# A change to a kernel

A Trainium2 kernel in raw Bass. Each change is traced through the code before it is run; then its result is given, and at the end why.

## The inputs

From the reference program:

~~~python
kernel_name = 'mk_xattn_ffn_d1_seqx_r2_0e7031'
~~~

The reference program's inputs, by name, type and shape:

~~~text
x: float32 [16, 256, 512]
ctx_1024: float32 [16, 256, 512]
L0_xattn_wq: float32 [512, 512]
L0_xattn_wk: float32 [512, 512]
L0_xattn_wv: float32 [512, 512]
L0_xattn_wo_w: float32 [512, 512]
L0_xattn_wo_b: float32 [512]
L0_ffn_W_in: float32 [512, 2048]
L0_ffn_b_in: float32 [2048]
L0_ffn_W_out: float32 [2048, 512]
L0_ffn_b_out: float32 [512]
~~~

## The kernel

This version passes the check below. Parts that the changes do not touch are left out, as marked.

~~~python
from contextlib import ExitStack
import numpy as np
import concourse.bass as bass
from concourse import mybir
ACT = mybir.ActivationFunctionType
ALU = mybir.AluOpType
AX_X = mybir.AxisListType.X
F32 = mybir.dt.float32
F32R = mybir.dt.float32r
BF16 = mybir.dt.bfloat16
F16 = mybir.dt.float16
I32 = mybir.dt.int32
ABSMAX = bass.bass_isa.ReduceOp.absmax
P = 128
NB, S, D = 16, 256, 512
H, DK = 16, 32
FF = 2048
TOK = NB * S
KC = D // P
NC4 = H // KC
WINDOW = 128
STACK = P // DK
MROW = 3 * DK
VW = DK + 1
GW = NC4 * VW
FC = FF // P
# ... lines 27 to 30 left out
SPILT = NT - KEPT
# ... lines 32 to 41 left out
def constants():
    half = D // 2
# ... lines 44 to 55 left out
def build(nc, t):
# ... lines 57 to 66 left out
    with ExitStack() as ctx:
# ... lines 68 to 72 left out
        ident = sb("ident", [P, P])
# ... lines 74 to 83 left out
        w_hi, w_lo = {}, {}
# ... lines 85 to 91 left out
        q_st = sb("q_st", [P, H, S], F32R, pa)
        k_st = sb("k_st", [P, H, S], F32R, pa)
        stage = sb("stage", [P, 2, KC, S], F32, pa)
        part_hi = {n: sb(n + "_hi", [P, KC, S], F32R, pa) for n in ("q", "k")}
        part_lo = {n: sb(n + "_lo", [P, KC, S], F32R, pa) for n in ("q", "k")}
        v_sb = sb("v_sb", [P, 2, 2, H, VW], F32, pa)
        probs = sb("probs", [P, 4, 2, S], F32, pa)
        t_hi = sb("t_hi", [P, KC, S], F32R, pa)
        t_lo = sb("t_lo", [P, KC, S], F32R, pa)
        ctx_raw = sb("ctx_raw", [P, KC, S], F32, pa)
        cT_hi = sb("cT_hi", [P, KC, S], F32R, pa)
        cT_lo = sb("cT_lo", [P, KC, S], F32R, pa)
# ... lines 104 to 106 left out
        x_res = sb("x_res", [P, 2, D], F32, pa)
        rt = sb("rt", [P, 2, 2, S], F32, pa)
        roped = sb("roped", [P, KC, S], F32, pa)
# ... lines 110 to 112 left out
        neg_max = sb("neg_max", [P, 2, P], F32, pa)
# ... lines 114 to 146 left out
        bank = [ctx.enter_context(nc.psum_tensor(f"bank{i}", [P, 512], F32)) for i in range(8)]
        ring = bank[0:2]
        kv_bank = bank[2:4]
        q_bank = bank[4:6]
        pv_bank = bank[6:8]
        c_in, ident_in, b_out_in = sem("c_in"), sem("ident_in"), sem("b_out_in")
        w_in = {n: sem("in_" + n) for n in ("wk", "wq", "wv", "wo")}
        w_hi_done, w_lo_done, const_done, sel_done = sem("w_hi_done"), sem("w_lo_done"), sem("const_done"), sem("sel_done")
# ... lines 155 to 159 left out
        ot_mm, ot_hi, ot_lo = sem("ot_mm"), sem("ot_hi"), sem("ot_lo")
        c_hi, c_lo = sem("c_hi"), sem("c_lo")
        v_mm, o_mm, v_done = sem("v_mm"), sem("o_mm"), sem("v_done")
        qk_mm = {n: sem(n + "_mm") for n in ("q", "k")}
        rope_step = {n: sem(f"rope_{n}_step") for n in ("q", "k")}
        hi_done = {n: sem(n + "_hi_done") for n in ("q", "k")}
        lo_done = {n: sem(n + "_lo_done") for n in ("q", "k")}
        stage_in = {n: sem(n + "_stage_in") for n in ("q", "k")}
        stacked = {n: sem(n + "_stacked") for n in ("q", "k")}
        s_mm, max_done, msplit, mT_mm, mT_done = (sem(n) for n in ("s_mm", "max_done", "msplit", "mT_mm", "mT_done"))
        st_mm, exp_done, p_ready, pv_mm = sem("st_mm"), sem("exp_done"), sem("p_ready"), sem("pv_mm")
        rec_done, onorm = sem("rec_done"), sem("onorm")
        xres_b, res_done = sem("xres_b"), sem("res_done")
        wq_chain, wq_round, wt_mm, wt_done = sem("wq_chain"), sem("wq_round"), sem("wt_mm"), sem("wt_done")
# ... lines 174 to 189 left out
        ROPE_OPS = 6
# ... lines 191 to 193 left out
        STAGED = 16 * (STACK - 1)
        SLOT = {"k": 0, "q": 1}
        ORDER = [NC4 * c + i for i in range(NC4) for c in range(KC)]
# ... lines 197 to 204 left out
        def wait(e, s, value):
            if isinstance(value, int) and value <= 0:
                return
            e.wait_ge(s, value)
        def chain(e, s, base, separate=False):
            n = [0]
            def link(ins):
# ... lines 212 to 214 left out
                if separate:
                    apart(e)
            link.count = n
            return link
        def rsqrt_seed(dve, link, v, r):
            link(dve.tensor_scalar(r.bitcast(I32), v.bitcast(I32), 1, None, ALU.logical_shift_right))
            link(dve.tensor_scalar(r.bitcast(I32), r.bitcast(I32), -1.0, RSQRT_SEED, ALU.mult, ALU.add))
        def rsqrt(e, link, v, r, tmp):
            for _ in range(3):
                link(e.tensor_tensor(tmp, r, r, ALU.mult))
                link(e.tensor_tensor(tmp, tmp, v, ALU.mult))
                link(e.tensor_scalar(tmp, tmp, -0.5, 1.5, ALU.mult, ALU.add))
                link(e.tensor_tensor(r, r, tmp, ALU.mult))
        def apart(e):
            e.sem_inc(passed, 1)
        v_flat = v_sb[:].rearrange("p a b h e -> p (a b h e)")[:, 0:KC * D]
        weight_stage = {"wk": v_flat.rearrange("p (c e) -> p c e", c=KC),
                        "wq": probs[:].rearrange("p a k q -> p a (k q)"),
                        "wv": stage[:].rearrange("p n (c a) t -> p (n c) (a t)", c=2),
                        "wo": probs[:].rearrange("p a k q -> p a (k q)")}
        block = ctx.enter_context(nc.Block())
        @block.sync
# ... lines 237 to 243 stand in the diff
                sp.dma_start(x_ln[:], x_rows[bass.ds(j, 1)].rearrange("o p s d -> p (o s) d")).then_inc(xln_in, 16)
            def load_xres(j):
                wait(sp, x1_out, 16 * j)
                apart(sp)
                wait(sp, y2_done, 2 * j)
                sp.dma_start(x_res[:], x_rows[bass.ds(j, 1)].rearrange("o p s d -> p (o s) d")).then_inc(xres_in, 16)
            def store_x1(j):
                sp.wait_ge(res_done, 2 * j + 2)
                sp.dma_start(x1_rows[bass.ds(j, 1)].rearrange("o p s d -> p (o s) d"), x_res[:]).then_inc(x1_out, 16)
# ... lines 253 to 267 stand in the diff
            load_ctx(0)
            for n in ("wk", "wq", "wv"):
                sp.dma_start(weight_stage[n], wsrc[n]).then_inc(w_in[n], 16)
# ... lines 271 to 275 left out
            load_xln(1)
            load_ctx(1)
            load_win(0)
# ... lines 279 to 303 stand in the diff
                step(2 * i, True, True, True, True)
                step(2 * i + 1, True, True, True, True)
            for b in range(NB - 4, NB):
# ... lines 307 to 358 left out
        def _(pe):
            def split3(out, lhs, rhs, first, last):
                (l_hi, l_lo), (r_hi, r_lo) = lhs, rhs
                pe.matmul(out, l_hi, r_hi, start=first, stop=False)
                pe.matmul(out, l_hi, r_lo, start=False, stop=False)
                return pe.matmul(out, l_lo, r_hi, start=False, stop=last)
# ... lines 365 to 371 stand in the diff
            def o_transposes(j, s):
                if s == 0:
                    pe.wait_ge(onorm, NC4 * (j + 1))
                for c in range(KC):
                    mm = pe.transpose(pv_bank[s][:, c * P:(c + 1) * P], o_n[:, s, c].rearrange("p i d -> p (i d)"), ident[:])
                mm.then_inc(ot_mm, 1)
            def v_tile(j, s):
                pe.wait_ge(rope_step["k"], ROPE_OPS * (j + 1))
                for c in range(KC):
                    tok = slice(s * P, (s + 1) * P)
                    mm = split3(kv_bank[s][:], (cT_hi[:, c, tok], cT_lo[:, c, tok]),
                                (w_hi["wv"][:, c], w_lo["wv"][:, c]), c == 0, c == KC - 1)
# ... lines 384 to 395 stand in the diff
                dst = (kv_bank if which == "k" else q_bank)[half]
                w = "w" + which
                for a in range(2):
                    e = slice((2 * half + a) * P, (2 * half + a + 1) * P)
                    for c in range(KC):
# ... lines 401 to 416 stand in the diff
                        pe.wait_ge(stacked[name], NC4 * b + n // KC + 1)
                if n < 2:
                    wait(pe, exp_done, H * b)
                else:
                    pe.wait_ge(max_done, 2 * (H * b + n - 1))
                for qb in range(2):
# ... lines 423 to 434 stand in the diff
                    pe.wait_ge(mT_done, NC4 * b + n // KC + 1)
                if n < 2:
                    pe.wait_ge(max_done, 2 * H * (b + 1))
                else:
                    pe.wait_ge(exp_done, H * b + n - 1)
                for kb in range(2):
                    mm = pe.matmul(ring[n % 2][:, kb * S:(kb + 1) * S], k_st[:, ORDER[n], kb * P:(kb + 1) * P],
                                   q_st[:, ORDER[n]], start=True, stop=True)
                mm.then_inc(st_mm, 1)
            def weighted(b, par, n):
                i, c = n // KC, n % KC
# ... lines 446 to 454 stand in the diff
                    for kb in range(2):
                        mm = pe.matmul(pv_bank[i % 2][:, qb * GW + c * VW:qb * GW + (c + 1) * VW],
                                       probs[:, n % 4, kb, qb * P:(qb + 1) * P], v_sb[:, par, kb, ORDER[n]],
                                       start=kb == 0, stop=kb == 1)
                mm.then_inc(pv_mm, 1)
# ... lines 460 to 469 stand in the diff
            pe.wait_ge(ident_in, 16)
            pe.wait_ge(const_done, CONSTS)
            x_transposes(0, 0)
            x_transposes(0, 1)
            for i, which in enumerate(("k", "q")):
                pe.wait_ge(w_lo_done, i + 1)
                qk_tile(0, which, 0)
                qk_tile(0, which, 1)
            pe.wait_ge(w_lo_done, 3)
            v_tile(0, 0)
            v_tile(0, 1)
            pe.wait_ge(sel_done, 1)
# ... lines 482 to 520 stand in the diff
            def q_transposes(n, par):
                for u in range(SUB):
                    pe.wait_ge(z_round, SUB * n + u + 1)
# ... lines 524 to 526 left out
                    for c in range(KC):
                        mm = pe.transpose(bank[4 + c][:, u * P:(u + 1) * P], xq[:, par, u, c * P:(c + 1) * P], ident[:])
                mm.then_inc(qt_mm, 1)
            def hidden_chunk(n, par, f):
# ... lines 531 to 534 left out
                for c in range(KC):
                    for part in (qT_hi, qT_lo):
                        mm = pe.matmul(bank[f % 4][:], win_int[:, c, f * P:(f + 1) * P], part[:, par, c],
                                       start=c == 0 and part is qT_hi, stop=c == KC - 1 and part is qT_lo)
                mm.then_inc(h_mm, 1)
# ... lines 540 to 554 left out
            def tile_c(i, par):
                wait(pe, y_done, SUB * (i - 1))
                for f in range(FC):
                    pe.wait_ge(ghi_done, FC * i + f + 1)
                    pe.wait_ge(glo_done, FC * i + f + 1)
                    for u in range(SUB):
                        for part in (g_hi, g_lo):
                            mm = pe.matmul(bank[4 * par + u][:], part[:, f % 4, u * P:(u + 1) * P], wout_int[:, f],
                                           start=f == 0 and part is g_hi, stop=f == FC - 1 and part is g_lo)
                    mm.then_inc(y_mm, 1)
# ... lines 565 to 570 left out
        def _(act):
            def split_hi(which, j):
                act.wait_ge(rope_step[which], ROPE_OPS * (j + 1))
                wait(act, stage_in[which], STAGED * NC4 * j)
                act.copy(part_hi[which][:], roped[:]).then_inc(hi_done[which], 1)
            def ctx_hi(j):
                act.wait_ge(ctx_in, 16 * (j + 1))
                wait(act, v_mm, 2 * j)
                act.copy(cT_hi[:], ctx_raw[:]).then_inc(c_hi, 1)
            def norm1(j):
                act.wait_ge(ln1_chain, LN_SC * (j + 1))
                for s in range(2):
                    act.activation(x_ln[:, s], x_ln[:, s], ACT.Identity, bias=nmr[:, s:s + 1],
                                   scale=rstd[:, s:s + 1]).then_inc(ln1_norm, 1)
            def lead(src, s, done):
                act.copy(t_hi[:, :, s * P:(s + 1) * P], src[s][:].rearrange("p (c t) -> p c t", c=KC)).then_inc(done, 1)
            def xt_lead(j, s):
                act.wait_ge(xt_mm, 2 * j + s + 1)
                lead(q_bank, s, xt_hi)
            def ot_lead(j, s):
                act.wait_ge(ot_mm, 2 * j + s + 1)
                lead(pv_bank, s, ot_hi)
            def v_copy(j, par, s):
                act.wait_ge(v_mm, 2 * j + s + 1)
                act.copy(v_sb[:, par, s, :, 0:DK], kv_bank[s][:].rearrange("p (h d) -> p h d", h=H)).then_inc(v_done, 1)
            def centre(j, s):
                if s == 0:
                    act.wait_ge(ln2_chain, LN2_OPS * (j + 1) - 1)
                    wait(act, dmax_done, 2 * j)
                act.activation(rt[:, s].rearrange("p c t -> p (c t)"), x_res[:, s], ACT.Identity, bias=mv[:, 1, s, 0:1], scale=-1.0).then_inc(y2_done, 1)
# ... lines 601 to 611 stand in the diff
                act.activation(probs[:, n % 4].rearrange("p k q -> p (k q)"), ring[n % 2][:], ACT.Exp,
                               scale=SCORE_SCALE).then_inc(exp_done, 1)
            act.wait_ge(xln_in, 16)
            norm1(0)
            ctx_hi(0)
            xt_lead(0, 0)
            xt_lead(0, 1)
            def weight_hi(n):
                act.wait_ge(w_in[n], 16)
                act.copy(w_hi[n][:], weight_stage[n]).then_inc(w_hi_done, 1)
            for n in ("wk", "wq", "wv"):
                weight_hi(n)
            split_hi("k", 0)
            split_hi("q", 0)
            weight_hi("wo")
# ... lines 627 to 645 stand in the diff
                    ot_lead(b - 1, 1)
# ... lines 647 to 664 stand in the diff
            ot_lead(NB - 1, 0)
            ot_lead(NB - 1, 1)
            centre(NB - 1, 0)
            centre(NB - 1, 1)
            act.wait_ge(y2_done, 2 * NB)
            act.drain().then_inc(a_done, 1)
            act.wait_ge(a_done, 4)
# ... lines 672 to 678 left out
            def lead(n, par):
                act.wait_ge(qt_mm, n + 1)
                for c in range(KC):
                    act.copy(qT_hi[:, par, c], bank[4 + c][:]).then_inc(qt_hi, 1)
            def tile_b(n, par, spilt, more):
                for f in range(FC):
                    act.wait_ge(h_mm, FC * n + f + 1)
                    if spilt:
# ... lines 687 to 692 left out
                        dst = h_ring[:, f % 4]
                    else:
                        dst = h_kept[:, (n - SPILT) * FC + f]
                    act.activation(dst, bank[f % 4][:], ACT.Gelu, bias=b_in[:, f:f + 1],
# ... lines 697 to 717 left out
            def lead_c(i, f):
# ... lines 719 to 723 left out
                act.copy(g_hi[:, f % 4], h_int[:, f % 4]).then_inc(ghi_done, 1)
# ... lines 725 to 745 left out
        def _(dve):
            def moments(link, src, which):
                for s in range(2):
                    link(dve.bn_stats(bn[:, which, s], src[:, s]))
                for s in range(2):
                    apart(dve)
                    link(dve.bn_aggr(mv[:, which, s], bn[:, which, s]))
            def ln1_moments(j):
                dve.wait_ge(xln_in, 16 * (j + 1))
                wait(dve, ln1_chain, LN_SC * j)
                link = chain(dve, ln1_moment, LN_ST * j)
                moments(link, x_ln, 0)
                wait(dve, ln1_norm, 2 * j)
                apart(dve)
                link(dve.tensor_scalar(veps[:], mv[:, 0, :, 1], EPS, None, ALU.add))
                rsqrt_seed(dve, link, veps[:], rstd[:])
                assert link.count[0] == LN_ST
            def ln2_moments(j):
                dve.wait_ge(res_done, 2 * (j + 1))
                wait(dve, y2_done, 2 * j)
                link = chain(dve, ln2_chain, LN2_OPS * j)
                moments(link, x_res, 1)
                link(dve.tensor_copy(ln2_mv[:, bass.ds(2 * j, 2)], mv[:, 1]))
                assert link.count[0] == LN2_OPS
# ... lines 770 to 772 left out
                                  apply_absolute_value=True).then_inc(dmax_done, 1)
            def residual(j, s):
# ... lines 775 to 781 stand in the diff
                apart(dve)
                for qb in range(2):
                    sc = ring[n % 2][:, qb * S:(qb + 1) * S]
                    dve.tensor_tensor_reduce(sc, sc, mask[:, qb], 1.0, NEG, ALU.add, ALU.max,
                                             row_max[:, qb, h:h + 1]).then_inc(max_done, 1)
            def split_max(b):
                dve.wait_ge(max_done, 2 * H * (b + 1))
                dve.tensor_scalar(neg_max[:, :, MROW:MROW + H].bitcast(F32R), row_max[:], -1.0, None, ALU.mult).then_inc(msplit, 1)
# ... lines 790 to 800 stand in the diff
                cos, sin = rope[:, 0], rope[:, 1]
                s = rope_step[which]
# ... lines 803 to 812 stand in the diff
                dve.tensor_tensor(roped[:, 2 * half:2 * half + 2], rt[:, 0], rt[:, 1],
                                  (ALU.subtract, ALU.add)[half]).then_inc(s, 1)
                dve.wait_ge(s, base + 3)
            def rest(src, s, lead, count, done):
                dve.wait_ge(lead, count)
                tok = slice(s * P, (s + 1) * P)
                dve.tensor_tensor(t_lo[:, :, tok], src[s][:].rearrange("p (c t) -> p c t", c=KC),
                                  t_hi[:, :, tok].bitcast(F32), ALU.subtract).then_inc(done, 1)
            def xt_rest(j, s):
                rest(q_bank, s, xt_hi, 2 * j + s + 1, xt_lo)
            def ot_rest(j, s):
                rest(pv_bank, s, ot_hi, 2 * j + s + 1, ot_lo)
            def normalise(b, i):
                src = pv_bank[i % 2][:, 0:2 * GW].rearrange("p (q c e) -> p q c e", q=2, c=KC)
                dve.wait_ge(pv_mm, H * b + KC * (i + 1))
                wait(dve, onorm, NC4 * b + i)
                dve.reciprocal(o_rec[:], src[:, :, :, DK:VW]).then_inc(rec_done, 1)
                dve.wait_ge(rec_done, NC4 * b + i + 1)
                dve.tensor_tensor(o_n[:, :, :, i], src[:, :, :, 0:DK], o_rec[:].to_broadcast([P, 2, KC, DK]), ALU.mult).then_inc(onorm, 1)
            def quantise_win(b):
                dve.wait_ge(win_in, 16 * (b + 1))
                wait(dve, wq_round, 2 * b)
                link = chain(dve, wq_chain, WQ_OPS * b)
                link(dve.tensor_reduce(w_s[:, 0:1], w_raw[:], AX_X, ALU.max, apply_absolute_value=True))
                link(dve.tensor_scalar(w_s[:, 1:2], w_s[:, 0:1], QMIN, None, ALU.max))
                link(dve.reciprocal(w_s[:, 2:3], w_s[:, 1:2]))
                link(dve.tensor_scalar(w_s[:, 3:4], w_s[:, 2:3], 127.0, None, ALU.mult))
                link(dve.tensor_copy(win_amax[:, bass.ds(b, 1)], w_s[:, 1:2]))
                assert link.count[0] == WQ_OPS
            ln1_moments(0)
            dve.memset(neg_max[:], 0.0).then_inc(const_done, 1)
            dve.memset(magic_c[:], MAGIC).then_inc(const_done, 1)
            dve.wait_ge(ident_in, 16)
            dve.tensor_copy(ident_b[:], ident[:]).then_inc(const_done, 1)
            dve.wait_ge(const_done, CONSTS)
            def weight_lo(i, n):
                dve.wait_ge(w_hi_done, i + 1)
                dve.tensor_tensor(w_lo[n][:], weight_stage[n], w_hi[n][:].bitcast(F32), ALU.subtract).then_inc(w_lo_done, 1)
            xt_rest(0, 0)
            xt_rest(0, 1)
            for i, n in enumerate(("wk", "wq", "wv")):
                weight_lo(i, n)
            dve.wait_ge(w_lo_done, 1)
            dve.memset(v_sb[:, :, :, :, DK:VW], 1.0).then_inc(ones_done, 1)
            dve.wait_ge(c_in, 16 * TABLES)
            for which in ("k", "q"):
                rotate(0, which, 0)
# ... lines 860 to 880 stand in the diff
                        for work in between[n // 2]:
# ... lines 882 to 902 stand in the diff
            ot_rest(NB - 1, 0)
            ot_rest(NB - 1, 1)
# ... lines 905 to 908 left out
            link(dve.tensor_scalar(veps2[:], ln2_mv[:, :, 1], EPS, None, ALU.add))
# ... lines 910 to 929 left out
            def round_tile(n, par):
                for u in range(SUB):
                    dve.wait_ge(z_done, SUB * n + u + 1)
                    dve.tensor_scalar(xq[:, par, u], xq[:, par, u], MAGIC, MAGIC, ALU.add, ALU.subtract).then_inc(z_round, 1)
            def rest(n, par):
                for c in range(KC):
                    dve.wait_ge(qt_hi, KC * n + c + 1)
                    dve.tensor_tensor(qT_lo[:, par, c], bank[4 + c][:], qT_hi[:, par, c], ALU.subtract).then_inc(qt_lo, 1)
            def quantise_wout(j, par):
# ... lines 939 to 948 left out
                link(dve.tensor_scalar(wo_raw[:, par], wo_raw[:, par], s[:, 3:4], MAGIC, ALU.mult, ALU.add))
                link(dve.tensor_scalar(wout_int[:, bass.ds(j, 1)].rearrange("p o d -> p (o d)"), wo_raw[:, par], MAGIC,
                                       wout_pow[:, col], ALU.subtract, ALU.mult))
                assert link.count[0] == WO_OPS
# ... lines 953 to 986 left out
            def integers(i, f):
                dve.wait_ge(hint_done, FC * i + f + 1)
                dve.tensor_scalar(h_int[:, f % 4], h_int[:, f % 4], MAGIC, wout_man[:, f:f + 1],
                                  ALU.subtract, ALU.mult).then_inc(g_done, 1)
            def result(i, par):
                dve.wait_ge(y_mm, FC * (i + 1))
                dve.wait_ge(xc_b, SUB * (i + 1))
                for u in range(SUB):
# ... lines 995 to 998 left out
                    dve.scalar_tensor_tensor(out=o_out[:, u % 2], in0=bank[4 * par + u][:], scalar=tiny[:, 6:7],
                                             in1=xq[:, par, u], op0=ALU.mult, op1=ALU.add).then_inc(y_done, 1)
            def tile_c(i, par, has_last):
                for f in range(FC):
                    integers(i, f)
                    dve.wait_ge(ghi_done, FC * i + f + 1)
                    dve.tensor_tensor(g_lo[:, f % 4], h_int[:, f % 4], g_hi[:, f % 4], ALU.subtract).then_inc(glo_done, 1)
# ... lines 1006 to 1010 left out
                tile_c(2 * i, 0, True)
                tile_c(2 * i + 1, 1, True)
# ... lines 1013 to 1024 stand in the diff
                    pool.tensor_tensor(x_res[:, s], x_res[:, s], wo_b[:], ALU.add).then_inc(xres_b, 1)
            def ln1_scale(j):
                pool.wait_ge(ln1_moment, LN_ST * (j + 1))
                link = chain(pool, ln1_chain, LN_SC * j, separate=True)
                apart(pool)
                rsqrt(pool, link, veps[:], rstd[:], nt_t[:])
                link(pool.tensor_tensor(nmr[:], mv[:, 0, :, 0], rstd[:], ALU.mult))
                link(pool.tensor_scalar(nmr[:], nmr[:], -1.0, None, ALU.mult))
                assert link.count[0] == LN_SC
            def round_win(b):
                pool.wait_ge(wq_chain, WQ_OPS * (b + 1))
                wait(pool, wt_mm, b)
                apart(pool)
                pool.tensor_scalar(w_raw[:], w_raw[:], w_s[:, 3:4], MAGIC, ALU.mult, ALU.add).then_inc(wq_round, 1)
                pool.wait_ge(wq_round, 2 * b + 1)
                apart(pool)
                pool.tensor_scalar(w_q[:], w_raw[:], MAGIC, None, ALU.subtract).then_inc(wq_round, 1)
            def band(b, n):
                pool.wait_ge(exp_done, H * b + n + 1)
                apart(pool)
                lower, upper = probs[:, n % 4, 0, P:2 * P], probs[:, n % 4, 1, 0:P]
                pool.affine_select(out=lower, in_=lower, compare_op=ALU.is_ge, fill=0.0, base=0,
                                   pattern=[[-1, P]], channel_multiplier=1).then_inc(p_ready, 1)
# ... lines 1048 to 1076 stand in the diff
            pool.drain().then_inc(a_done, 1)
            pool.wait_ge(a_done, 4)
            pool.wait_ge(bset, 1)
# ... lines 1080 to 1083 left out
            def bias_tile(i, par):
                pool.wait_ge(xc_in[par], 8 * i + (16 if par == 0 else 8))
                for u in range(SUB):
                    pool.tensor_tensor(xq[:, par, u], xq[:, par, u], b_out[:], ALU.add).then_inc(xc_b, 1)
# ... lines 1088 to 1090 left out
_WEIGHTS = {"wq": "L0_xattn_wq", "wk": "L0_xattn_wk", "wv": "L0_xattn_wv", "wo": "L0_xattn_wo_w"}
def kernel(**inputs):
# ... lines 1093 to 1095 left out
    arrays = {"x": a["x"].reshape(TOK, D), "ctxT": a["ctx_1024"].reshape(TOK, D).T}
# ... lines 1097 to 1108 left out
    t["out"] = nc.dram_tensor("out_0", (TOK, D), F32, kind="ExternalOutput").ap()
    build(nc, t)
    r = _run(nc, [{"in_" + n: v for n, v in arrays.items()}], core_ids=[0])
    return r.results[0]["out_0"].reshape(NB, S, D)
~~~

## The check

Each version is built for the chip and then run in the instruction-level simulator with its race detector on. The run must end, and the outputs must be finite and agree with the reference within bounds. A version can fail by a data race, a semaphore race, a deadlock, NaN or inf, wrong values, a read of memory that it has not written, or a refusal by the build. The simulator fills memory that was never written with NaN and refuses most reads of bytes that still belong to an earlier tile. The race detector takes semaphore waits and drains, with what follows from them, as order. Queue order serves between TensorE's matmuls and transposes, except in the row-tile case below; on another engine it does not order a compute instruction's write after an earlier compute instruction's read, whatever the distance. It also counts as data races, when nothing orders them, two engines on one PSUM bank and 32-partition quadrant, reads included; two matmuls from different row tiles of one tiling mode into one bank and quadrant; and two Pool instructions in which different Q7 cores both read or both write the same 16 partitions, the cores being counted from each operand's start partition. A wait on an engine's compute instruction covers its earlier compute instructions. Most reads of SBUF or PSUM bytes last written under another tensor's name are refused, padding included.

## Change 1, to the kernel above

~~~diff
--- before.py
+++ after.py
@@ -237,7 +237,7 @@
         def _(sp):
             def load_ctx(j):
                 wait(sp, c_hi, j)
-                wait(sp, c_lo, j)
+                wait(sp, c_lo, 2 * j)
                 sp.dma_start(ctx_raw[:], ctx_cols[:, :, bass.ds(j * S, S)]).then_inc(ctx_in, 16)
             def load_xln(j):
                 wait(sp, xt_mm, 2 * j)
@@ -253,15 +253,14 @@
             def load_win(j):
                 wait(sp, wq_round, 2 * j)
                 sp.dma_start(w_raw[:], win_rows[bass.ds(j, 1)].rearrange("o p d -> p (o d)")).then_inc(win_in, 16)
-            def stage_group(j, i):
+            def stage_group(n, j, i):
                 rows = slice(DK * i, DK * (i + 1))
-                for n, blocks in (("k", (part_hi, part_lo, part_hi)), ("q", (part_hi, part_hi, part_lo))):
-                    if i == 0:
-                        sp.wait_ge(lo_done[n], j + 1)
-                        apart(sp)
-                    wait(sp, stacked[n], NC4 * j + i)
-                    for r, part in enumerate(blocks):
-                        sp.dma_start(stage[DK * r:DK * (r + 1), SLOT[n]], part[n][rows].bitcast(F32)).then_inc(stage_in[n], 16)
+                if i == 0:
+                    sp.wait_ge(lo_done[n], 2 * (j + 1))
+                    apart(sp)
+                wait(sp, stacked[n], NC4 * j + i)
+                for r, part in enumerate({"k": (part_hi, part_lo, part_hi), "q": (part_hi, part_hi, part_lo)}[n]):
+                    sp.dma_start(stage[DK * r:DK * (r + 1), SLOT[n]], part[n][rows].bitcast(F32)).then_inc(stage_in[n], 16)
             wsrc = {n: t[n].rearrange("(c p) e -> p c e", p=P) for n in ("wk", "wq", "wv", "wo")}
             load_xln(0)
             sp.dma_start(ident[:], t["c_ident"]).then_inc(ident_in, 16)
@@ -279,25 +278,33 @@
             sp.wait_ge(w_lo_done, 2)
             sp.dma_start(weight_stage["wo"], wsrc["wo"]).then_inc(w_in["wo"], 16)
             sp.wait_ge(w_lo_done, 3)
-            stage_group(0, 0)
-            stage_group(0, 1)
+            stage_group("k", 0, 0)
+            stage_group("q", 0, 0)
+            stage_group("k", 0, 1)
+            stage_group("q", 0, 1)
             load_ctx(2)
+            stage_group("k", 0, 2)
+            stage_group("k", 0, 3)
             def step(b, has_o, has_proj, has_xt, has_next):
-                stage_group(b, 2)
+                stage_group("q", b, 2)
                 if has_o:
                     load_xres(b - 1)
+                stage_group("q", b, 3)
                 if has_xt:
                     load_xln(b + 2)
-                stage_group(b, 3)
+                if has_proj:
+                    stage_group("k", b + 1, 0)
+                    stage_group("k", b + 1, 1)
+                    stage_group("q", b + 1, 0)
+                    stage_group("k", b + 1, 2)
                 if has_next:
                     load_ctx(b + 3)
                 if has_proj:
-                    stage_group(b + 1, 0)
+                    stage_group("q", b + 1, 1)
+                    stage_group("k", b + 1, 3)
+                    load_win(b + 1)
                 if has_o:
                     store_x1(b - 1)
-                if has_proj:
-                    stage_group(b + 1, 1)
-                    load_win(b + 1)
             step(0, False, True, True, True)
             step(1, True, True, True, True)
             with sp.Fori(1, NB // 2 - 2) as i:
@@ -365,7 +372,8 @@
             def x_transposes(j, s):
                 if s == 0:
                     pe.wait_ge(ln1_norm, 2 * j + 2)
-                wait(pe, rope_step["q"], ROPE_OPS * j)
+                    wait(pe, wt_done, j - 1)
+                    wait(pe, rope_step["q"], ROPE_OPS * j)
                 for c in range(KC):
                     mm = pe.transpose(q_bank[s][:, c * P:(c + 1) * P], x_ln[:, s, c * P:(c + 1) * P], ident[:])
                 mm.then_inc(xt_mm, 1)
@@ -384,12 +392,11 @@
                 mm.then_inc(v_mm, 1)
             def qk_tile(j, which, half):
                 src = (t_hi, t_lo) if which == "q" else (cT_hi, cT_lo)
-                if which == "k" and half == 0:
-                    pe.wait_ge(c_hi, j + 1)
-                    pe.wait_ge(c_lo, j + 1)
-                    wait(pe, mT_done, NC4 * (j - 1))
-                elif which == "k":
-                    wait(pe, wt_done, j - 1)
+                if which == "k":
+                    if half == 0:
+                        pe.wait_ge(c_hi, j + 1)
+                        pe.wait_ge(c_lo, 2 * (j + 1))
+                    wait(pe, res_done, 2 * (j - 2) + half - 1)
                 elif half == 0:
                     pe.wait_ge(xt_hi, 2 * j + 2)
                     pe.wait_ge(xt_lo, 2 * j + 2)
@@ -401,16 +408,25 @@
                         mm = split3(dst[:, a * S:(a + 1) * S], (w_hi[w][:, c, e], w_lo[w][:, c, e]),
                                     (src[0][:, c], src[1][:, c]), c == 0, c == KC - 1)
                 mm.then_inc(qk_mm[which], 1)
-            def o_tile(j, s):
-                if s == 0:
-                    pe.wait_ge(ot_hi, 2 * (j + 1))
-                    pe.wait_ge(ot_lo, 2 * (j + 1))
-                    pe.wait_ge(w_lo_done, 4)
-                for c in range(KC):
+            def o_products(j, has_proj):
+                for s in range(2):
                     tok = slice(s * P, (s + 1) * P)
-                    mm = split3(pv_bank[s][:], (t_hi[:, c, tok], t_lo[:, c, tok]),
-                                (w_hi["wo"][:, c], w_lo["wo"][:, c]), c == 0, c == KC - 1)
-                mm.then_inc(o_mm, 1)
+                    if s == 0:
+                        pe.wait_ge(ot_hi, 2 * (j + 1))
+                        pe.wait_ge(ot_lo, 2 * (j + 1))
+                        pe.wait_ge(w_lo_done, 4)
+                    if has_proj:
+                        pe.wait_ge(v_done, 2 * (j + 2) + s + 1)
+                    else:
+                        pe.wait_ge(res_done, 2 * j)
+                    for c in range(KC):
+                        parts = ((t_hi, "hi"), (t_hi, "lo"), (t_lo, "hi"))
+                        for m, (part, w) in enumerate(parts):
+                            mm = pe.matmul(kv_bank[s][:], part[:, c, tok], (w_hi if w == "hi" else w_lo)["wo"][:, c],
+                                           start=c == 0 and m == 0, stop=c == KC - 1 and m == 2)
+                            if c == KC - 1 and m == 2:
+                                mm.then_inc(o_mm, 1)
+                            yield
             def scores(b, n):
                 if n % KC == 0:
                     for name in ("k", "q"):
@@ -423,12 +439,11 @@
                     mm = pe.matmul(ring[n % 2][:, qb * S:(qb + 1) * S], q_st[0:MROW, ORDER[n], qb * P:(qb + 1) * P],
                                    k_st[0:MROW, ORDER[n]], start=True, stop=True)
                 mm.then_inc(s_mm, 1)
-            def max_transposes(b, has_proj):
+            def max_transposes(b):
                 pe.wait_ge(msplit, 2 * (b + 1))
-                if has_proj:
-                    pe.wait_ge(v_done, 2 * b + 3)
+                wait(pe, ot_lo, 2 * b)
                 for qb in range(2):
-                    mm = pe.transpose(kv_bank[0][:, qb * P:(qb + 1) * P], neg_max[:, qb], ident[:])
+                    mm = pe.transpose(pv_bank[1][:, qb * P:(qb + 1) * P], neg_max[:, qb], ident[:])
                 mm.then_inc(mT_mm, 1)
             def scores_t(b, n):
                 if n % KC == 0:
@@ -446,9 +461,9 @@
                 pe.wait_ge(p_ready, 2 * (H * b + n + 1))
                 if n == 0:
                     pe.wait_ge(v_done, 2 * (b + 1))
-                    wait(pe, res_done, 2 * b - 1)
+                    wait(pe, ot_lo, 2 * b - 1)
                 elif n == KC:
-                    wait(pe, res_done, 2 * b)
+                    pe.wait_ge(mT_done, NC4 * (b + 1))
                 elif c == 0:
                     pe.wait_ge(onorm, NC4 * b + i - 1)
                 for qb in range(2):
@@ -460,10 +475,10 @@
             def w_transposes(b, has_proj):
                 pe.wait_ge(wq_round, 2 * (b + 1))
                 if has_proj:
-                    pe.wait_ge(v_done, 2 * b + 4)
+                    pe.wait_ge(rope_step["q"], ROPE_OPS * (b + 2))
                 else:
                     pe.wait_ge(wt_done, b)
-                dst = kv_bank[1][:].bitcast(BF16)
+                dst = q_bank[0][:].bitcast(BF16)
                 for c in range(KC):
                     mm = pe.transpose(dst[:, c * P:(c + 1) * P], w_q[:, c * P:(c + 1) * P], ident_b[:])
                 mm.then_inc(wt_mm, 1)
@@ -482,39 +497,40 @@
             pe.wait_ge(ones_done, 1)
             LAG = 3
             def step(b, par, has_c, has_o, has_proj, has_xt):
-                tiles = []
-                if has_proj:
-                    tiles += [lambda: (x_transposes(b + 1, 0), x_transposes(b + 1, 1), qk_tile(b + 1, "k", 0)),
-                              lambda: qk_tile(b + 1, "k", 1),
-                              lambda: qk_tile(b + 1, "q", 0), lambda: qk_tile(b + 1, "q", 1)]
+                tiles = [[] for _ in range(H // 2)]
+                if has_proj:
+                    tiles[0] += [lambda: qk_tile(b + 1, "k", 0)]
+                    tiles[1] += [lambda: qk_tile(b + 1, "k", 1), lambda: x_transposes(b + 1, 0), lambda: x_transposes(b + 1, 1)]
                 if has_o:
-                    tiles += [lambda: (o_transposes(b - 1, 0), o_transposes(b - 1, 1))]
-                if has_proj:
-                    tiles += [lambda: v_tile(b + 1, 0), lambda: v_tile(b + 1, 1)]
-                n = 0
-                for tile in tiles:
-                    for _ in range(2):
-                        scores(b, n)
-                        n += 1
-                    tile()
-                while n < H:
+                    tiles[2] += [lambda: o_transposes(b - 1, 0), lambda: o_transposes(b - 1, 1)]
+                if has_proj:
+                    tiles[3] += [lambda: qk_tile(b + 1, "q", 0)]
+                    tiles[4] += [lambda: qk_tile(b + 1, "q", 1)]
+                    tiles[6] += [lambda: v_tile(b + 1, 0)]
+                    tiles[7] += [lambda: v_tile(b + 1, 1)]
+                for n in range(H):
                     scores(b, n)
-                    n += 1
-                if has_o:
-                    o_tile(b - 1, 0)
-                    o_tile(b - 1, 1)
-                max_transposes(b, has_proj)
+                    if n % 2:
+                        for tile in tiles[n // 2]:
+                            tile()
+                max_transposes(b)
+                heavy = o_products(b - 1, has_proj) if has_o else iter(())
+                for _ in range(5):
+                    next(heavy, None)
                 for n in range(H + LAG):
                     if n < H:
                         scores_t(b, n)
+                    for _ in range(1 + (n % 4 == 0)):
+                        next(heavy, None)
                     if n >= LAG:
                         weighted(b, par, n - LAG)
+                assert next(heavy, "none") == "none"
                 w_transposes(b, has_proj)
             steps(pe, step)
             o_transposes(NB - 1, 0)
             o_transposes(NB - 1, 1)
-            o_tile(NB - 1, 0)
-            o_tile(NB - 1, 1)
+            for _ in o_products(NB - 1, False):
+                pass
             pe.wait_ge(res_done, 2 * NB)
             pe.drain().then_inc(a_done, 1)
             pe.wait_ge(a_done, 4)
@@ -601,11 +617,11 @@
             def max_copy(b, i):
                 act.wait_ge(mT_mm, b + 1)
                 act.copy(q_st[MROW:P, i::NC4, :],
-                         kv_bank[0][MROW:P, 0:S].rearrange("p (o t) -> p o t", o=1).to_broadcast([P - MROW, KC, S])).then_inc(mT_done, 1)
-            def stack_late(j, i):
-                for n, st in (("k", k_st), ("q", q_st)):
-                    act.wait_ge(stage_in[n], STAGED * (NC4 * j + i + 1))
-                    act.copy(st[0:MROW, i::NC4, :], stage[0:MROW, SLOT[n]]).then_inc(stacked[n], 1)
+                         pv_bank[1][MROW:P, 0:S].rearrange("p (o t) -> p o t", o=1).to_broadcast([P - MROW, KC, S])).then_inc(mT_done, 1)
+            def stack_q(j, i):
+                act.wait_ge(stage_in["q"], STAGED * (NC4 * j + i + 1))
+                wait(act, st_mm, H * (j - 1) + KC * (i + 1))
+                act.copy(q_st[0:MROW, i::NC4, :], stage[0:MROW, SLOT["q"]]).then_inc(stacked["q"], 1)
             def softmax_exp(b, n):
                 act.wait_ge(st_mm, H * b + n + 1)
                 wait(act, pv_mm, H * b + n - 3)
@@ -627,19 +643,19 @@
             v_copy(0, 0, 0)
             v_copy(0, 0, 1)
             ctx_hi(1)
-            norm1(1)
+            stack_q(0, 0)
+            stack_q(0, 1)
             def step(b, par, has_c, has_o, has_proj, has_xt):
+                stack_q(b, 2)
                 if has_c:
                     centre(b - 2, 0)
                     centre(b - 2, 1)
                 if has_proj:
+                    norm1(b + 1)
+                stack_q(b, 3)
+                if has_proj:
                     xt_lead(b + 1, 0)
                     xt_lead(b + 1, 1)
-                stack_late(b, 2)
-                if has_xt:
-                    norm1(b + 2)
-                stack_late(b, 3)
-                if has_proj:
                     split_hi("k", b + 1)
                 if has_o:
                     ot_lead(b - 1, 0)
@@ -647,18 +663,20 @@
                 if has_proj:
                     v_copy(b + 1, 1 - par, 0)
                     v_copy(b + 1, 1 - par, 1)
-                if has_xt:
-                    ctx_hi(b + 2)
-                if has_proj:
-                    split_hi("q", b + 1)
                 max_copy(b, 0)
                 for n in range(H):
                     softmax_exp(b, n)
                     if n in (1, 3, 5):
                         max_copy(b, (n + 1) // 2)
+                    if n == 4 and has_proj:
+                        split_hi("q", b + 1)
+                    if n == 8 and has_xt:
+                        ctx_hi(b + 2)
+                    if n in (12, 14) and has_proj:
+                        stack_q(b + 1, (n - 12) // 2)
                 act.wait_ge(wt_mm, b + 1)
                 act.copy(win_int[:, :, bass.ds(b * P, P)],
-                         kv_bank[1][:].bitcast(BF16)[:, 0:D].rearrange("p (c f) -> p c f", c=KC)).then_inc(wt_done, 1)
+                         q_bank[0][:].bitcast(BF16)[:, 0:D].rearrange("p (c f) -> p c f", c=KC)).then_inc(wt_done, 1)
             steps(act, step)
             centre(NB - 2, 0)
             centre(NB - 2, 1)
@@ -775,7 +793,7 @@
                 dve.wait_ge(o_mm, 2 * j + s + 1)
                 if s == 0:
                     dve.wait_ge(xres_b, 2 * (j + 1))
-                dve.tensor_tensor(x_res[:, s], pv_bank[s][:], x_res[:, s], ALU.add).then_inc(res_done, 1)
+                dve.tensor_tensor(x_res[:, s], kv_bank[s][:], x_res[:, s], ALU.add).then_inc(res_done, 1)
             def row_maxima(b, n):
                 h = ORDER[n]
                 dve.wait_ge(s_mm, H * b + n + 1)
@@ -790,11 +808,10 @@
                 dve.wait_ge(msplit, 2 * b + 1)
                 dve.scalar_tensor_tensor(out=neg_max[:, :, MROW + H:P].bitcast(F32R), in0=row_max[:], scalar=-1.0,
                                          in1=neg_max[:, :, MROW:MROW + H], op0=ALU.mult, op1=ALU.subtract).then_inc(msplit, 1)
-            def stack_early(j, i):
-                for n, st in (("k", k_st), ("q", q_st)):
-                    dve.wait_ge(stage_in[n], STAGED * (NC4 * j + i + 1))
-                    wait(dve, st_mm, H * (j - 1) + KC * (i + 1))
-                    dve.tensor_copy(st[0:MROW, i::NC4, :], stage[0:MROW, SLOT[n]]).then_inc(stacked[n], 1)
+            def stack_k(j, i):
+                dve.wait_ge(stage_in["k"], STAGED * (NC4 * j + i + 1))
+                wait(dve, st_mm, H * (j - 1) + KC * (i + 1))
+                dve.tensor_copy(k_st[0:MROW, i::NC4, :], stage[0:MROW, SLOT["k"]]).then_inc(stacked["k"], 1)
             def rotate(j, which, half):
                 base = ROPE_OPS * j + 3 * half
                 a, b = (z[:].rearrange("p (c s) -> p c s", c=2) for z in (q_bank if which == "q" else kv_bank))
@@ -803,10 +820,10 @@
                 if half == 0:
                     dve.wait_ge(qk_mm[which], 2 * (j + 1))
                     if which == "k":
-                        wait(dve, lo_done["q"], j)
+                        wait(dve, lo_done["q"], 2 * j)
                         wait(dve, dmax_done, 2 * (j - 2))
                     else:
-                        dve.wait_ge(lo_done["k"], j + 1)
+                        dve.wait_ge(lo_done["k"], 2 * (j + 1))
                 dve.tensor_tensor(rt[:, 0], a, (cos, sin)[half], ALU.mult).then_inc(s, 1)
                 dve.tensor_tensor(rt[:, 1], b, (sin, cos)[half], ALU.mult).then_inc(s, 1)
                 dve.wait_ge(s, base + 2)
@@ -860,21 +877,18 @@
                 rotate(0, which, 1)
             weight_lo(3, "wo")
             ln1_moments(1)
-            stack_early(0, 0)
-            stack_early(0, 1)
+            for i in range(NC4):
+                stack_k(0, i)
             def step(b, par, has_c, has_o, has_proj, has_xt):
                 between = {p: [] for p in range(H // 2)}
-                if has_proj:
-                    between[0] += [lambda: xt_rest(b + 1, 0), lambda: xt_rest(b + 1, 1)]
                 if has_c:
                     between[0] += [lambda: largest(b - 2, 0), lambda: largest(b - 2, 1)]
-                if has_xt:
-                    between[1] += [lambda: ln1_moments(b + 2)]
-                if has_proj:
-                    for p, which, half in ((2, "k", 0), (3, "k", 1), (6, "q", 0)):
-                        between[p] += [lambda which=which, half=half: rotate(b + 1, which, half)]
+                if has_proj:
+                    between[1] += [lambda: rotate(b + 1, "k", 0)]
+                    between[2] += [lambda: xt_rest(b + 1, 0), lambda: xt_rest(b + 1, 1)]
+                    between[3] += [lambda: rotate(b + 1, "k", 1)]
                 if has_o:
-                    between[5] += [lambda: ot_rest(b - 1, 0), lambda: ot_rest(b - 1, 1)]
+                    between[6] += [lambda: ot_rest(b - 1, 0), lambda: ot_rest(b - 1, 1)]
                 for n in range(H):
                     row_maxima(b, n)
                     if n % 2:
@@ -882,21 +896,27 @@
                             work()
                 split_max(b)
                 if has_proj:
+                    rotate(b + 1, "q", 0)
                     rotate(b + 1, "q", 1)
+                    stack_k(b + 1, 0)
+                quantise_win(b)
+                normalise(b, 0)
+                if has_xt:
+                    ln1_moments(b + 2)
+                if has_proj:
+                    stack_k(b + 1, 1)
                 if has_o:
                     residual(b - 1, 0)
+                normalise(b, 1)
+                if has_proj:
+                    stack_k(b + 1, 2)
+                normalise(b, 2)
+                if has_o:
                     residual(b - 1, 1)
-                quantise_win(b)
-                normalise(b, 0)
-                if has_o:
                     ln2_moments(b - 1)
-                if has_proj:
-                    stack_early(b + 1, 0)
-                normalise(b, 1)
-                normalise(b, 2)
                 normalise(b, 3)
                 if has_proj:
-                    stack_early(b + 1, 1)
+                    stack_k(b + 1, 3)
             steps(dve, step)
             largest(NB - 2, 0)
             largest(NB - 2, 1)
@@ -1013,12 +1033,16 @@
             result(NT - 1, 1)
         @block.gpsimd
         def _(pool):
-            def split_lo(which, j):
-                pool.wait_ge(hi_done[which], j + 1)
-                pool.tensor_tensor(part_lo[which][:], roped[:], part_hi[which][:].bitcast(F32), ALU.subtract).then_inc(lo_done[which], 1)
-            def ctx_lo(j):
-                pool.wait_ge(c_hi, j + 1)
-                pool.tensor_tensor(cT_lo[:], ctx_raw[:], cT_hi[:].bitcast(F32), ALU.subtract).then_inc(c_lo, 1)
+            def split_lo(which, j, half):
+                c = slice(2 * half, 2 * half + 2)
+                if half == 0:
+                    pool.wait_ge(hi_done[which], j + 1)
+                pool.tensor_tensor(part_lo[which][:, c], roped[:, c], part_hi[which][:, c].bitcast(F32), ALU.subtract).then_inc(lo_done[which], 1)
+            def ctx_lo(j, half):
+                c = slice(2 * half, 2 * half + 2)
+                if half == 0:
+                    pool.wait_ge(c_hi, j + 1)
+                pool.tensor_tensor(cT_lo[:, c], ctx_raw[:, c], cT_hi[:, c].bitcast(F32), ALU.subtract).then_inc(c_lo, 1)
             def bias_x(j):
                 pool.wait_ge(xres_in, 16 * (j + 1))
                 for s in range(2):
@@ -1048,29 +1072,32 @@
                 pool.affine_select(out=upper, in_=upper, compare_op=ALU.is_ge, fill=0.0, base=0,
                                    pattern=[[1, P]], channel_multiplier=-1).then_inc(p_ready, 1)
             ln1_scale(0)
-            ctx_lo(0)
+            ctx_lo(0, 0)
+            ctx_lo(0, 1)
             pool.wait_ge(c_in, 16 * TABLES)
-            pool.wait_ge(c_lo, 1)
+            pool.wait_ge(c_lo, 2)
             pool.tensor_copy(k_st[MROW:P], sel[MROW:P].rearrange("p (h o) -> p h o", o=1).to_broadcast([P - MROW, H, S])).then_inc(sel_done, 1)
             pool.wait_ge(sel_done, 1)
-            split_lo("k", 0)
-            split_lo("q", 0)
-            ctx_lo(1)
-            ln1_scale(1)
+            for which in ("k", "q"):
+                split_lo(which, 0, 0)
+                split_lo(which, 0, 1)
+            ctx_lo(1, 0)
+            ctx_lo(1, 1)
             def step(b, par, has_c, has_o, has_proj, has_xt):
+                if has_proj:
+                    ln1_scale(b + 1)
                 if has_o:
                     bias_x(b - 1)
-                if has_xt:
-                    ln1_scale(b + 2)
-                if has_proj:
-                    split_lo("k", b + 1)
-                if has_xt:
-                    ctx_lo(b + 2)
-                if has_proj:
-                    split_lo("q", b + 1)
+                if has_proj:
+                    split_lo("k", b + 1, 0)
+                    split_lo("k", b + 1, 1)
                 for n in range(H):
                     band(b, n)
-                    if n == 8:
+                    if n in (5, 6) and has_proj:
+                        split_lo("q", b + 1, n - 5)
+                    if n in (9, 11) and has_xt:
+                        ctx_lo(b + 2, (n - 9) // 2)
+                    if n == 13:
                         round_win(b)
             steps(pool, step)
             bias_x(NB - 1)
~~~

### Trace

1. Hunks, in diff order.
 - SP: `load_ctx` waits `c_lo` at `2 * j`. `stage_group` is split per name, with `lo_done` at `2 * (j + 1)`, and the order of staging groups changes.
 - PE `x_transposes`: waits `wt_done` at j-1 and `rope_step["q"]`, for s=0 only; writes q_bank.
 - PE `qk_tile` k: waits `c_lo` doubled and `res_done`; writes kv_bank.
 - PE `o_tile` becomes the generator `o_products`, writing kv_bank and reading t_hi/t_lo.
 - PE `max_transposes` moves to pv_bank[1], `weighted` waits change, and `w_transposes` moves to q_bank[0].
 - PE `step`: tiles get fixed positions, with `o_transposes` now at tiles[2] and the q tiles at tiles[3] and tiles[4].
 - ACT: `max_copy` source, `stack_q`, and a new order of norm1, xt_lead, ctx_hi and split_hi q; the win_int copy reads q_bank[0].
 - DVE: `residual` reads kv_bank, `stack_k`, new `rotate` counts and positions, new tail order.
 - Pool: `split_lo` and `ctx_lo` are halved, with new positions.

2. Doubled semaphores. `ctx_lo(j, 0)` and `ctx_lo(j, 1)` each add 1 to c_lo, so context j is complete at 2j+2. `qk_tile` waits `2 * (j + 1)`, `load_ctx(j)` waits 2j, and the prologue waits 2 after context 0. `split_lo` likewise gives `lo_done` 2j+2, matched by `stage_group` and by `rotate` q; `rotate` k waits 2j for the previous q. All counts agree.

3. Does kv_bank stay ordered? Step b runs k tiles (b+1), v tiles (b+1), then products (b-1).
 - k half 0 waits res_done `2*(j-2)+half-1`. For b=5, j=6 that is 7, and `residual(3, 0)` gives 2·3+1=7. Half 1 waits 8, which is `residual(3, 1)`.
 - For b=0 that wait vanishes. The k tile waits c_hi 2 from `ctx_hi(1)`, which follows `v_copy(0,0,0)` and `v_copy(0,0,1)` on ACT, so the bank reads are covered. At b=1, c_hi 3 comes from `ctx_hi(2)` at n == 8 of step 0, after v_copy of 1.
 - The v tiles wait all six k rope steps. Products with j=b-1 wait v_done `2*(j+2)+s+1`, the copy of tile b+1 half s. In the last block, `res_done` 2j covers the previous residual. The bank is ordered.

4. q_bank[0]. `w_transposes(b)` waits rope_step q at 6(b+2), so the rotation of b+1 has finished reading. `x_transposes(b+1)` waits wt_done b, the copy made in step b-1. At the end `wt_done` b guards the last transposes. This closes.

5. pv_bank[1] in `max_transposes(b)`: `ot_lo` 2b means both ot_rest reads of b-1 are done, and each of those waited for its ot_hi, so ACT's reads are behind it too. `weighted` at n=4 waits mT_done 4(b+1), all four max copies. `o_transposes` waits onorm. Closed.

6. Can the new interleaving lock up?
 - Exp 14 is followed by `stack_q(b+1, 1)`. It needs SP's q group 1, queued behind `load_ctx(b+3)`. That needs c_lo 2(b+3), whose second half is Pool's after band 11, needing exp 11 only.
 - SP's k group 2 needs `stack_k(b+1, 1)`. That needs st_mm 16b+8, and DVE reaches it after `normalise(b, 0)`, which needs pv_mm 16b+4.
 - `scores_t(7)` needs exp 6, and exp 6 needs pv_mm 16b+3, all earlier. `max_copy(b, 3)` follows exp 5 and precedes weighted 4.
 - No cycle appears.

7. t_hi and t_lo are shared by the x path and the o path. `xt_lead(b+1, s)` fills t_hi with x data, q tiles read it through `(src[0][:, c], src[1][:, c])`, then `ot_lead(b-1, s)` refills it. xt_lead waits xt_mm, which on PE follows the o products of step b-1, so that direction closes.

8. The other direction: what holds `ot_lead(b-1, 0)` until the q tiles of b+1 have read t_hi? Its only own wait is `act.wait_ge(ot_mm, 2 * j + s + 1)`. Take b=1, the first step with has_o and has_proj. PE runs scores 0..5, then tiles[2] issues `o_transposes(0, 0)` and `o_transposes(0, 1)`, raising ot_mm to 1 and 2. `qk_tile(2, "q", 0)` follows scores 7, and `qk_tile(2, "q", 1)` follows scores 9. Thus ot_mm reaches its values before either q tile is issued. In the old list o_transposes came after both q tiles, so that wait did cover them.

9. Could an earlier ACT instruction carry the order? Before ot_lead, ACT in step 1 does stack_q, norm1(2), stack_q, `xt_lead(2, ...)` and `split_hi("k", 2)`. The last waits `rope_step["k"]` at 18. DVE reaches that in between[3], after `row_maxima(1, 7)`, which waits s_mm 24, that is scores index 7. On PE scores 7 stands before `qk_tile(2, "q", 0)`, so s_mm 24 says nothing of it. The stage_in wait of split_hi k concerns block 1's staging, already done. The stack_q waits are stage_in q and older st_mm; norm1 waits ln1_chain; xt_lead waits xt_mm, raised at tiles[1]. None waits qk_mm["q"] or anything after it.

10. The overwrite and the read touch the same bytes: `lead` writes `t_hi[:, :, s*P:(s+1)*P]` for s=0 and 1, and each q tile half reads `t_hi[:, c]` over all 256 tokens for every c. ACT's write and PE's read are on independent queues; the Trainium skill's overview says engines synchronise only through semaphores. In time PE may well read first, since the DVE rotation and a 1024-element ACT copy stand in between, so values may come out right. The order is still absent.

11. t_lo by contrast: `ot_rest(b-1, s)` stands in between[6], after `row_maxima(b, 13)`, which waits s_mm for scores 13, later than the q tile behind scores 9. t_lo closes; only t_hi is open.

12. Forecast. The t_hi conflict between `ot_lead(b-1, s)` and `qk_tile(b+1, "q", half)` is unordered from step 1 onward on every schedule, and a detector that counts semaphore order would report it. No deadlock, count mismatch or bank conflict found elsewhere comes before it. The expected first failure is a data race on t_hi.

Verdict before the run: it fails with a data race (chance of passing: 4 in 100).

### Result

The version failed with a data race.

~~~text
RaceCondition: Single-core race (core 0)
WRITE(t_hi) without proper synchronization with prior op READ(t_hi) which is PE instruction #501, but this WRITE is only synchronized with PE instructions through #470.
Prior Instruction I-1660 :  PE Matmult out=[dt.float32@bank5_set:[[512, 128], [1, 256]]] in=[dt.float32r@t_hi_set:[[1024, 128], [1, 256]], dt.float32r@wq_lo_set+256:[[2048, 128], [1, 128]]] start_tensor_calc=False stop_tensor_calc=False tile_size=(128, 128) tile_position=(0, 0) 
Current Instruction I-5495 : ACT TensorCopy wait:S[ot_mm]>=1 out=[dt.float32r@t_hi_set:[[1024, 128], [256, 4], [1, 128]]] in=[dt.float32@bank6_set:[[512, 128], [1, 512]]]  update:S[ot_hi]++1
~~~

## Trying a fix

Steps 8 to 10 found this fault. The WRITE(t_hi), I-5495 waiting `ot_mm` >= 1, is `ot_lead(0, 0)`; the READ(t_hi), PE #501 into bank5, is `qk_tile(2, "q", 1)`. Coverage ends at #470. ACT needs a wait on `qk_mm["q"]`, preserving the new PE order.

~~~diff
--- before.py
+++ after.py
@@ -659,4 +659,6 @@
                     split_hi("k", b + 1)
                 if has_o:
+                    if has_proj:
+                        act.wait_ge(qk_mm["q"], 2 * (b + 2))
                     ot_lead(b - 1, 0)
                     ot_lead(b - 1, 1)
~~~

Tile b+1's second q half raises `qk_mm["q"]` to 2(b+2), so both halves precede either `ot_lead`. The new wait needs scores 9 and `row_maxima` 7; its x leads precede it on ACT, and DVE wants `ot_hi` only after `row_maxima` 13, so no cycle appears. Without has_proj, no q tile intervenes. The main risk is another race hidden by this first report, since the change moves many buffers. Chance of passing: 86 in 100.

The patched version passed the check.

The pass confirms that the race is gone, with no deadlock or second fault behind it, though the patched version was not run on a chip. The patch cures the fault: ACT waits for both q halves of block b+1 before either copy into `t_hi`. It keeps the new PE order; the two copies, and what follows them on ACT, start only after those reads. Moving `o_transposes` behind `qk_tile(b + 1, "q", 1)` in `tiles[4]` is another place to mend, untested.

## Why change 1 failed

The deciding rule, that engines are ordered only by semaphores, stands in the Trainium skill's architecture overview, which calls unsynced access to the same memory a real hazard. Before the change both q tiles were issued ahead of `o_transposes`, so `ot_mm` covered their reads. On a chip the copy could therefore feed attention output into q; whether its timing does so is not run.

The trace in hindsight. The forecast was right and by the true cause. Steps 8 and 9 decided it, and they hold. Step 6 has a false detail: "`scores_t(7)` needs exp 6". The wait is `H * b + n - 1`, that is 16b+6, met by exp index 5 in the numbering that the step uses for exp 11; its conclusion stands. The pass bears out, for the check, the no-cycle claim of step 6 and the bank claims of steps 3 to 5, since the patched version keeps those lines. Step 10's remark that PE may read first is a guess at timing, not run.

To carry over. When a reordering moves the producer of a semaphore ahead of other work on its queue, check every buffer whose reuse relied on that semaphore covering the moved-past instructions, here `ot_mm` covering the q tiles' reads of `t_hi`.
